# Finer-grained normalise and store of the last batch, and a later first rank product and copy in the opening step

A Trainium2 kernel in raw Bass, reviewed for correctness before it was run.

## The reference

~~~python
import numpy as np
import jax
import jax.numpy as jnp
def _softmax(x, axis=-1):
    return jax.nn.softmax(x, axis=axis)
def _gelu(x):
    return jax.nn.gelu(x, approximate=True)
def _silu(x):
    return jax.nn.silu(x)
def _sigmoid(x):
    return jax.nn.sigmoid(x)
def _layernorm(x, axis=-1, eps=1e-05):
    m = jnp.mean(x, axis=axis, keepdims=True)
    v = jnp.var(x, axis=axis, keepdims=True)
    return (x - m) / jnp.sqrt(v + eps)
def _scatter_add(tgt, idx, src, axis=0):
    return tgt.at[idx].add(src)
def _segment_sum(src, seg, n):
    return jax.ops.segment_sum(src, seg, n)
kernel_name = 'mk_adj_resnorm_d1_adj_r2_5afd79'
def setup_inputs(seed: int=0):
    np.random.seed(seed)
    _w = jnp.asarray
    def _rec_inputs():
        import jax
        import jax.numpy as jnp
        _gk = jax.random.key(seed)
        x = -0.0005146 + 1 * jax.random.normal(jax.random.fold_in(_gk, 1), (8, 1024, 128), jnp.float32)
        _w = (1.0 + jnp.arange(1024, dtype=jnp.float32)) ** (-0.5)
        _w = _w / _w.mean()
        _pij = jnp.clip(0.0078125 * _w[:, None] * _w[None, :], 0.0, 1.0)
        _a = jax.random.uniform(jax.random.fold_in(_gk, 2), (8, 1024, 1024)) < _pij
        adj = _a.astype(jnp.int32)
        return (x, adj)
    x, adj = _rec_inputs()
    def _L0_gnn_setup():
        import jax, jax.numpy as jnp
        import numpy as np
        B, N, C, OUT, S = (4, 1024, 128, 128, 25)
        DENSITY = 0.008
        key = jax.random.key(seed)
        kA, kX, kW = jax.random.split(key, 3)
        A = jax.random.bernoulli(kA, DENSITY, (B, N, N)).astype(jnp.int32)
        X = jax.random.normal(kX, (B, N, C), dtype=jnp.float32)
        W = jax.random.normal(kW, (2 * C, OUT), dtype=jnp.float32) * np.float32(1.0 / np.sqrt(2 * C))
        b = jnp.zeros((OUT,), dtype=jnp.float32)
        return {'A': A, 'X': X, 'W': W, 'b': b}
    _L0_gnn_all = _L0_gnn_setup()
    _L0_gnn_in = {k: v for k, v in _L0_gnn_all.items() if k in ('W', 'b')}
    del _L0_gnn_all
    return {'x': x, 'adj': adj, 'L0_gnn_W': _L0_gnn_in['W'], 'L0_gnn_b': _L0_gnn_in['b']}
def reference(x, adj, L0_gnn_W, L0_gnn_b):
    import jax
    import jax.numpy as jnp
    def _L0_gnn_ref(A, X, W, b):
        import jax, jax.numpy as jnp
        import numpy as np
        B, N, C, OUT, S = (4, 1024, 128, 128, 25)
        DENSITY = 0.008
        mask = A != 0
        neg_inf = jnp.float32(-jnp.inf)
        pri = -jnp.arange(N, dtype=jnp.float32)
        scores = jnp.where(mask, pri, neg_inf)
        vals, idx = jax.lax.top_k(scores, S)
        valid = vals > neg_inf
        feats = jax.vmap(lambda x, i: x[i])(X, idx)
        feats = jnp.where(valid[..., None], feats, neg_inf)
        agg = feats.max(axis=2)
        degree = mask.sum(axis=-1)
        agg = jnp.where((degree <= S)[..., None], jnp.maximum(agg, 0.0), agg)
        h = jnp.concatenate([X, agg], axis=-1)
        out = jax.nn.relu(jnp.einsum('bnf,fo->bno', h, W) + b)
        return out
    x = _layernorm(x + _L0_gnn_ref(adj, x, L0_gnn_W, L0_gnn_b), axis=-1)
    return x
_drawn_inputs = setup_inputs
def setup_inputs(seed=0):
    import zlib
    import numpy as np
    out = dict(_drawn_inputs(seed))
    spreads = {'L0_gnn_b': (0.0, 0.1)}
    factors = {}
    for name, (base, spread) in spreads.items():
        noise = np.random.default_rng([zlib.crc32(name.encode()), seed]).standard_normal(out[name].shape)
        drawn = base * np.exp(spread * noise) if base else spread * noise
        out[name] = jnp.asarray(drawn.astype(out[name].dtype))
    for name, factor in factors.items():
        out[name] = (out[name] * factor).astype(out[name].dtype)
    return out
~~~

## The kernel before

This version passed the check below.

Parts that the change does not touch are left out, as marked.

~~~python
import concourse.bass as bass
from concourse import mybir
from contextlib import ExitStack
F32 = mybir.dt.float32
BF16 = mybir.dt.bfloat16
I32 = mybir.dt.int32
U32 = mybir.dt.uint32
ALU = mybir.AluOpType
ACT = mybir.ActivationFunctionType
AX = mybir.AxisListType
P = 128
K = 25
EPS = 1e-5
BIG = 3.0e38
MARK = 256
RANKS8 = 8
ROUNDS = -(-(K + 1) // RANKS8)
LAST_STEP = 2 * ROUNDS
BANK = 4
PARTS = 3
BANKS = 2
BUFFERS = 3
FRONT = 7
DEPTHS = {1: (12, 7, 6, 6, 6, 5, 5, 5),
# ... lines 25 to 27 left out
DEEPER = 2
TURNS = {1: 0, 3: 1}
LOW = 6
HIGH_BLOCKS = 2
ACT_RANKS = 2
SHARED = {1: (((0, 11), (3, 5), (4, 6), (5, 5), (7, 5)), ((0, 12), (1, 7), (3, 6), (4, 5), (6, 5))),
# ... lines 34 to 36 left out
SHARES = max(len(shared) for shared in SHARED.values())
def banks(depths, shared):
# ... lines 39 to 44 left out
    for run in runs + [tuple((kb, r - 1, 1) for kb, r in slot) for slot in shared]:
        n = run[0][2]
        for bank in filled:
            used = max(piece[3] + piece[2] for piece in bank)
            if used + n <= BANK:
                break
        else:
            bank, used = [], 0
            filled.append(bank)
# ... lines 54 to 58 left out
def groups(depths, shared):
# ... lines 60 to 62 left out
    first = [len(filled) * g // count for g in range(count + 1)]
    return [[(kb, r, n, BANK * h + place) for h, bank in enumerate(filled[first[g]:first[g + 1]])
             for kb, r, n, place in bank] for g in range(count)]
def build(nc, x, adj, W, b, out):
    B, N, C = x.shape
    NT = N // P
    MT = NT - 1
    MAIN = B * MT
    EXTRA = NT * DEEPER // (2 * BANK)
    LEVELS = 2
    VIOLS = NT + 1 + SHARES
    GROUPS = {s: groups(DEPTHS[s], SHARED[s]) for s in range(1, NT)}
    COUNT = {s: len(GROUPS[s]) for s in range(1, NT)}
    FIRST = {s: sum(COUNT[t] for t in range(1, s)) for s in range(1, NT)}
    BATCH_GROUPS = sum(COUNT.values())
    MAX_GROUPS = max(COUNT.values())
    HOTS = {s: DEPTHS[s][0] - ACT_RANKS for s in DEPTHS}
    RANKS = max(d[0] for d in DEPTHS.values())
    assert FRONT == MT
    SLOTS = {s: [max(n + place for kb, r, n, place in group) for group in GROUPS[s]] for s in GROUPS}
    assert all({place + k for kb, r, n, place in group for k in range(n)} == set(range(SLOTS[s][p]))
               for s in GROUPS for p, group in enumerate(GROUPS[s]))
    assert all(sum(piece[2] for group in GROUPS[s] for piece in group) == sum(DEPTHS[s]) for s in GROUPS)
    assert all(d[HIGH_BLOCKS] <= LOW and list(d) == sorted(d, reverse=True) for d in DEPTHS.values())
    KINDS = [[t for t in DEPTHS if DEPTHS[t] == d] for d in sorted(set(DEPTHS.values()), reverse=True)]
# ... lines 88 to 90 left out
    ALIKE = [(min(alike), max(alike)) for alike in ([t for t in SHARED if SHARED[t] == SHARED[a]] for a in (1, 2, 4))]
    REACHES = 1 + sum(len(slot) for a, z in ALIKE for slot in SHARED[a])
    TABLES = 8 + sum(len(runs(DEPTHS[kind[0]])) for kind in KINDS)
# ... lines 94 to 98 left out
    with ctx:
        def sb(name, shape, dt):
            return ctx.enter_context(nc.sbuf_tensor(name, shape, dt))
        def psum(name, shape, dt):
            return ctx.enter_context(nc.psum_tensor(name, shape, dt))
        def sem(name):
            return ctx.enter_context(nc.semaphore(name))
# ... lines 106 to 132 left out
        V = sb("V", [P, 2, MT, NT, P], BF16)
# ... lines 134 to 172 left out
        NV = LEVELS * MT * VIOLS
# ... lines 174 to 211 left out
        s_mean = sem("means_ready")
        s_square = sem("squares_summed")
        s_hot1 = sem("first_rank_onehots_ready")
        s_hot2 = sem("second_rank_onehots_ready")
        s_distance = sem("distances_ready")
        s_std = sem("std_ready")
        s_affine = sem("scale_shift_ready")
        s_norm = sem("normalised")
        s_store = [sem(f"stored{q}") for q in range(2)]
        s_ex = sem("extraction0_step")
        s_adj0 = sem("adj0_loaded")
# ... lines 223 to 244 left out
        ON_VECTOR = (4, 5, 6, 7)
# ... lines 246 to 251 left out
            return max(r + n for kb, r, n, place in GROUPS[s][p])
        def slots_of(q, s, p):
            return pairs[(BATCH_GROUPS * q + FIRST[s] + p) % BUFFERS][:, 0:SLOTS[s][p]]
        PLACES = [(BATCH_GROUPS * q + FIRST[s] + p) % BUFFERS for q in range(2) for s in range(1, NT) for p in range(COUNT[s])]
        def since_last_use(q, s, p):
            g = BATCH_GROUPS * q + FIRST[s] + p
            return next(k for k in range(1, len(PLACES)) if PLACES[g - k] == PLACES[g])
        def picked_two_before(i, q, s):
            return pair_no(i, q, s - 1, 0) if s > 1 else pair_no(i, q, 1, 0) - COUNT[MT]
        def ahead(i, q, s, k):
            t = s - 1 + k
            b = q + t // MT
            i, q, s = i + b // 2, b % 2, t % MT + 1
            return None if isinstance(i, int) and 2 * i + q >= B else (i, q, s)
        SEQUENCE = [*range(1, MT), 0, MT]
        ORDER = {t: SEQUENCE.index(t) for t in range(NT)}
        def run(step):
            for batch in range(B):
                step(batch // 2, batch % 2, batch == B - 1)
        def following(i, q):
            return (i, 1) if q == 0 else (i + 1, 0)
        def preceding(i, q):
            return (i, 0) if q == 1 else (i - 1, 1)
        def is_first(i, q):
            return isinstance(i, int) and i == 0 and q == 0
        block = ctx.enter_context(nc.Block())
        @block.sync
        def _(sp):
            def load_x(i, q):
                sp.dma_start(x_sb[:, q], x_tiles[bass.ds(2 * i + q, 1)].rearrange("a p t c -> p (a t) c")
                             ).then_inc(s_x[q], 16)
            def load_adj(i, q, s):
                sp.dma_start(adj_sb[:, par(q, s)], adj_tiles[bass.ds(2 * NT * i + NT * q + s, 1)]
                             .rearrange("a p n -> p (a n)")).then_inc(s_adj[par(q, s)], 16)
            def transpose_mask(i, q, s):
                n = pos(i, q, s)
                sp.wait_ge(s_mask, n + 1)
                sp.nop(nofuse=True)
                if not (isinstance(n, int) and n < 2):
                    sp.wait_ge(s_Vp, 2 * (n - 1))
                    sp.nop(nofuse=True)
                    sp.wait_ge(s_cnt, n - 1)
                    sp.nop(nofuse=True)
                sp.dma_start_transpose(maskT[:, par(q, s)].rearrange("p (k i) -> p k i", i=P), mask[:, par(q, s)]
                                       ).then_inc(s_mT[par(q, s)], 16)
            def load_adj0(i, q):
                sp.dma_start(g_adj[0][:, :], adj_tiles[bass.ds(2 * NT * i + NT * q, 1)]
                             .rearrange("a p n -> p (a n)")).then_inc(s_adj0, 16)
            def store(i, q):
                sp.wait_ge(s_norm, NT * (2 * i + q + 1))
                sp.dma_start(out_tiles[bass.ds(2 * i + q, 1)].rearrange("a p t c -> p (a t) c"),
                             y_sb[:, q]).then_inc(s_store[q], 16)
            def step(i, q, last):
                ni, nq = following(i, q)
                for s in range(1, NT):
                    to_load = ahead(i, q, s, FRONT + 3)
                    if to_load:
                        sp.wait_ge(s_mask, pos(*to_load) - 1)
                        load_adj(*to_load)
                    to_turn = ahead(i, q, s, FRONT + 1)
                    if to_turn:
                        transpose_mask(*to_turn)
                    if s == 1 and not last:
                        sp.wait_ge(s_ex, LAST_STEP * (2 * i + q) + 1)
                        load_adj0(ni, nq)
                    if s == 2 and not last:
                        if not is_first(i, q):
                            sp.wait_ge(s_y, NT * (2 * i + q))
                        load_x(ni, nq)
                    if s == 1 and not (isinstance(i, int) and i == 0):
                        store(i - 1, q)
            load_adj0(0, 0)
            load_adj(0, 0, 1)
            load_adj(0, 0, 2)
            load_x(0, 0)
            sp.dma_start(w_sb[:, :, :], W.rearrange("(h f) o -> f h o", h=2)).then_inc(s_const, 16)
            for k in range(PARTS):
                sp.dma_start(bias[k:k + 1, :], b.rearrange("(a d) -> a d", a=1)).then_inc(s_bias, 16)
            for n in range(2, FRONT + 3):
                sp.wait_ge(s_mask, n - 1)
                load_adj(*ahead(0, 0, 1, n))
            transpose_mask(*ahead(0, 0, 1, FRONT))
            run(step)
            store(B // 2 - 1, 0)
            for a, z in ((0, MT), (MT, NT)):
                sp.wait_ge(s_norm, NT * (B - 1) + z)
                sp.dma_start(out_tiles[B - 1, :, a:z], y_sb[:, 1, a:z]).then_inc(s_store[1], 16)
            sp.wait_ge(s_store[0], 16 * (B // 2))
            sp.wait_ge(s_store[1], 16 * (B // 2 + 1))
        @block.gpsimd
        def _(pool):
            pool.memset(ident[:, :], 0.0).then_inc(s_ptab, 1)
            pool.memset(iota_work[:, :], 1.0).then_inc(s_ptab, 1)
            pool.iota(falling[:, :], [[-1, N]], base=N, channel_multiplier=0,
                      allow_small_or_imprecise_dtypes=True).then_inc(s_falling, 1)
            pool.memset(ones_row[:, :], 1.0).then_inc(s_tab, 1)
            pool.memset(ones_bf[:, :], 1.0).then_inc(s_tab, 1)
            pool.memset(eps[:, :], EPS).then_inc(s_tab, 1)
            pool.memset(first_bias[:, :], 2.0 - MARK).then_inc(s_tab, 1)
            pool.memset(second_bias[:, :], MARK - 2.0).then_inc(s_tab, 1)
            pool.memset(one[:, :], 1.0).then_inc(s_tab, 1)
            pool.wait_ge(s_ptab, 2)
            pool.affine_select(out=ident[:, :], in_=ident[:, :], compare_op=ALU.not_equal, fill=1.0,
                               base=0, pattern=[[-1, P]], channel_multiplier=1).then_inc(s_ptab, 1)
# ... lines 356 to 389 left out
            GATHER = -(-K // 5)
            def gather0(i, q, s):
                if s == 1:
                    wait(s_idx0, 2 * i + q + 1)
                    if not is_first(i, q):
                        wait(s_g0max, 2 * i + q)
                gather(0, s_g0, range(GATHER * (s - 1), min(GATHER * s, K)))
# ... lines 397 to 429 left out
            def step(i, q, last):
                ni, nq = following(i, q)
                pi, pq = preceding(i, q)
                for s in range(1, NT):
                    if s <= 5:
                        gather0(i, q, s)
                    if s > 1:
                        if s == 2 and not (isinstance(i, int) and i == 0):
                            wait(s_store[q], 16 * i)
                        residual(i, q, s - 1)
                    elif not is_first(i, q):
                        residual(pi, pq, 0)
                        residual(pi, pq, MT)
# ... lines 443 to 468 left out
            for a, z in ALIKE:
                for j, slot in enumerate(SHARED[a]):
                    for kb, r in slot:
                        pool.memset(reach[:, j, a - 1:z, kb], float(r)).then_inc(s_reach, 1)
# ... lines 473 to 478 left out
        def _(act):
            def make_mask(i, q, s):
                n = pos(i, q, s)
                act.wait_ge(s_adj[par(q, s)], 16 * nth(i, q, s))
                if n >= MT + 2:
                    act.wait_ge(s_mT[par(q, s)], 16 * turn_no(n - 2))
                elif n >= 2:
                    act.wait_ge(s_turnp, 2 * (n - 1))
                nc.scalar.activation(mask[:, par(q, s)], adj_sb[:, par(q, s)].bitcast(U32), ACT.Sign).then_inc(s_mask, 1)
            def copy_V(i, q, s, h):
                n = pos(i, q, s)
                act.wait_ge(s_Vp, 2 * n + h + 1)
                if not (isinstance(n, int) and n < 2 * MT):
                    act.wait_ge(s_agg, n - 2 * MT + 1)
                nc.scalar.activation(V[:, q, s - 1, 4 * h:4 * h + 4], p_V[:, :].rearrange("p (b i) -> p b i", i=P),
                                     ACT.Copy).then_inc(s_V, 1)
            def copy_xt(i, q, h):
                act.wait_ge(s_xt, 2 * (2 * i + q) + h + 1)
                if not (isinstance(i, int) and i == 0):
                    act.wait_ge(s_out, MT * (2 * i + q - 1))
                    act.wait_ge(s_out0, 2 * i + q - 1)
                nc.scalar.activation(xt_sb[:, q, 4 * h:4 * h + 4], p_V[:, :].rearrange("p (b i) -> p b i", i=P),
                                     ACT.Copy).then_inc(s_xtc, 1)
            def split_high(i, q):
                act.wait_ge(s_x[q], 16 * (i + 1))
                if not (isinstance(i, int) and i == 0):
                    act.wait_ge(s_agg, MT * (2 * i + q - 1))
                nc.scalar.activation(x_part[:, q, 0], x_sb[:, q], ACT.Copy).then_inc(s_high, 1)
            def split_mid(i, q):
                act.wait_ge(s_rest, NT * (2 * i + q + 1))
                nc.scalar.activation(x_part[:, q, 1], x_rest[:, :, :], ACT.Copy).then_inc(s_mid, 1)
            def first_rank(i, q, s):
                m = pos(i, q, s)
                act.wait_ge(s_V, 2 * m + 2)
                if not (isinstance(m, int) and m < 2):
                    act.wait_ge(s_pair, picked_two_before(i, q, s))
                nc.scalar.activation(hot[:, par(q, s), 0], V[:, q, s - 1], ACT.Relu, bias=first_bias[:, 0:1],
                                     scale=-1.0).then_inc(s_hot1, 1)
            def second_distance(i, q, s):
                m = pos(i, q, s)
                if not (isinstance(m, int) and m == 0):
                    act.wait_ge(s_hot2, m)
                nc.scalar.activation(distance[:, :, :], V[:, q, s - 1], ACT.Square, bias=second_bias[:, 0:1]
                                     ).then_inc(s_distance, 1)
            def second_rank(i, q, s):
                m = pos(i, q, s)
                act.wait_ge(s_distance, m + 1)
                nc.scalar.activation(hot[:, par(q, s), 1], distance[:, :, :], ACT.Relu, bias=one[:, 0:1],
                                     scale=-1.0).then_inc(s_hot2, 1)
            def relu(i, q, t):
                n = NT * (2 * i + q) + ORDER[t]
                if t == 0:
                    act.wait_ge(s_out0, 2 * i + q + 1)
                else:
                    act.wait_ge(s_out, pos(i, q, t) + 1)
                if not (isinstance(n, int) and n < 2):
                    act.wait_ge(s_y, n - 1)
                nc.scalar.activation(relu_sb[:, ORDER[t] % 2], p_out, ACT.Relu).then_inc(s_relu, 1)
            def step(i, q, last):
                ni, nq = following(i, q)
                pi, pq = preceding(i, q)
                for s in range(1, NT):
                    m = pos(i, q, s)
                    nxt = ahead(i, q, s, 1)
                    to_rank, to_mask = ahead(i, q, s, FRONT), ahead(i, q, s, FRONT + 2)
                    if s == 1 and not is_first(i, q):
                        relu(pi, pq, 0)
                    if s == 2 and not is_first(i, q):
                        relu(pi, pq, MT)
                    if nxt:
                        first_rank(*nxt)
                        second_distance(*nxt)
                    if to_rank:
                        copy_V(*to_rank, 0)
                    if nxt:
                        second_rank(*nxt)
                    if to_mask:
                        make_mask(*to_mask)
                    if s > 1:
                        relu(i, q, s - 1)
                    if s in TURNS:
                        copy_xt(i, q, TURNS[s])
                    if s == MT:
                        act.wait_ge(s_agg0t, 2 * i + q + 1)
                        nc.scalar.activation(agg0_t[:, :], p_xt, ACT.Copy).then_inc(s_agg0c, 1)
                    if not is_first(i, q):
                        before = 2 * i + q - 1
                        if s in (2, 3):
                            means(before, pq, range(4 * (s - 2), 4 * (s - 1)))
                        if s in (4, 5):
                            squares(before, pq, range(4 * (s - 4), 4 * (s - 3)))
                        if s == 5:
                            deviation(before, pq)
                    if to_rank:
                        copy_V(*to_rank, 1)
                    if s in (6, 7) and not is_first(i, q):
                        normalise(2 * i + q - 1, pq, range(4 * (s - 6), 4 * (s - 5)))
                    if last and s == MT - 1:
                        means(B - 1, 1, range(0, 4))
                    if last and s == MT:
                        squares(B - 1, 1, range(0, 4))
                    if s == 3 and not last:
                        split_high(ni, nq)
                    if s == 5 and not last:
                        split_mid(ni, nq)
            def means(batch, q, places):
                for k in places:
                    t = SEQUENCE[k]
                    if k == places[0]:
                        act.wait_ge(s_y, NT * batch + places[-1] + 1)
                    nc.scalar.activation(row_work[:, t], y_sb[:, q, t], ACT.Copy, scale=-1.0 / C,
                                         accum_out=mean_neg[:, q, t:t + 1]).then_inc(s_mean, 1)
            def squares(batch, q, places):
                for k in places:
                    t = SEQUENCE[k]
                    if k == places[0]:
                        act.wait_ge(s_mean, NT * batch + places[-1] + 1)
                    nc.scalar.activation(row_work[:, t], y_sb[:, q, t], ACT.Square, bias=mean_neg[:, q, t:t + 1],
                                         accum_out=square_sum[:, q, t:t + 1]).then_inc(s_square, 1)
            def normalise(batch, q, places):
                act.wait_ge(s_affine, batch + 1)
                for k in places:
                    t = SEQUENCE[k]
                    nc.scalar.activation(y_sb[:, q, t], y_sb[:, q, t], ACT.Identity,
                                         bias=shift[:, q, t:t + 1], scale=rstd[:, q, t:t + 1]).then_inc(s_norm, 1)
            def deviation(batch, q, a=0, z=NT):
                act.wait_ge(s_square, NT * batch + z)
                nc.scalar.activation(std[:, q, a:z], square_sum[:, q, a:z], ACT.Sqrt, bias=eps[:, 0:1],
                                     scale=1.0 / C).then_inc(s_std, 1)
            def copy_turned(t, h):
                act.wait_ge(s_turnp, 2 * (t - 1) + h + 1)
                if t > 2:
                    act.wait_ge(s_Vp, 2 * (t - 2))
                    act.wait_ge(s_cnt, t - 2)
                nc.scalar.activation(maskT[:, par(0, t), h * N // 2:(h + 1) * N // 2],
                                     pairs[2][:, BANK * h:BANK * (h + 1)].rearrange("p k i -> p (k i)"),
                                     ACT.Copy).then_inc(s_tcopy[h], 1)
            make_mask(0, 0, 1)
            act.wait_ge(s_ptab, 5)
            nc.scalar.activation(ident_bf[:, :], ident[:, :], ACT.Copy).then_inc(s_tab2, 1)
            nc.scalar.activation(rank_bf[:, :], rank_of[:, :], ACT.Copy).then_inc(s_tab2, 1)
            for t in range(1, MT + 1):
                make_mask(*ahead(0, 0, 1, t))
                copy_turned(t, 0)
                if t not in ON_VECTOR:
                    copy_turned(t, 1)
                if t == 2:
                    split_high(0, 0)
                if t == 3:
                    act.wait_ge(s_tab, TABLES)
                    first_rank(0, 0, 1)
                if t == 4:
                    second_distance(0, 0, 1)
                    split_mid(0, 0)
                if t == 5:
                    second_rank(0, 0, 1)
            make_mask(*ahead(0, 0, 1, MT + 1))
            run(step)
            relu(B // 2 - 1, 1, 0)
            means(B - 1, 1, range(4, MT))
            squares(B - 1, 1, range(4, MT))
            deviation(B - 1, 1, 0, MT)
            relu(B // 2 - 1, 1, MT)
            means(B - 1, 1, range(MT, NT))
            squares(B - 1, 1, range(MT, NT))
            deviation(B - 1, 1, MT, NT)
        @block.vector
        def _(dve):
            def one_hots(i, q, s, ranks):
                u = par(q, s)
                m = pos(i, q, s)
                for r in ranks:
                    if r == ACT_RANKS:
                        if not (isinstance(m, int) and m < 2):
                            dve.wait_ge(s_pair, picked_two_before(i, q, s))
                        dve.wait_ge(s_V, 2 * m + 2)
                    blocks = sum(d > r for d in DEPTHS[s])
                    dst = hot[:, u, r, 0:blocks] if r < LOW else hot_high[:, u, r - LOW, 0:blocks]
                    dve.tensor_scalar(dst, V[:, q, s - 1, 0:blocks], float(r + 1 - MARK), None, ALU.is_equal
                                      ).then_inc(s_hot, 1)
# ... lines 659 to 668 left out
            def extra_reduce(i, q, s):
# ... lines 670 to 675 left out
                dve.tensor_tensor(maxima, maxima, more[:, :, :], ALU.max).then_inc(s_xdone, 1)
            def step_written(batch, st):
                if st > 0:
                    dve.wait_ge(s_ex, LAST_STEP * batch + st)
            def extraction(w, batch, steps, bp, drained=True):
                def after_last(st):
                    if drained:
                        dve.drain()
                for st in steps:
# ... lines 685 to 687 left out
                    elif st < LAST_STEP:
# ... lines 689 to 691 left out
                        if st % 2:
                            ins = dve.max(val, g_score[w][:, :])
                        else:
                            ins = dve.match_replace(g_score[w][:, :], val, g_score[w][:, :], 0.0)
                    else:
                        val, pick = g_val[w], g_pick[w]
                        after_last(st)
# ... lines 699 to 707 left out
                        dve.scalar_tensor_tensor(out=g_idx[w][:, :], in0=pick[:, :], scalar=-1.0,
                                                 in1=row_base[:, bass.ds(batch, 1)].to_broadcast([P, K]),
                                                 op0=ALU.mult, op1=ALU.add
                                                 ).then_inc(s_idx0 if w == 0 else s_fidx, 1)
                        continue
                    if w == 0:
                        ins.then_inc(s_ex, 1)
            def gathered_max(w, bp, signal, steps):
                feat = g_feat[w]
                for st in steps:
# ... lines 718 to 724 left out
                    elif st == 4:
                        dve.tensor_tensor(g_max[w][:, :], feat[:, 0], feat[:, 1], ALU.max
                                          ).then_inc(s_g0max if w == 0 else s_fstep, 1)
                    else:
                        dve.tensor_scalar(g_agg[w][:, :], g_max[w][:, :], g_bound[w][:, bp, 0:1],
                                          g_bound[w][:, bp, 1:2], ALU.max, ALU.mult).then_inc(signal, 1)
# ... lines 731 to 746 left out
            def count_violations(i, q):
                dve.wait_ge(s_cnt, MT * (2 * i + q + 1))
                if not is_first(i, q):
                    dve.wait_ge(s_relu, NT * (2 * i + q) - 1)
                cnt = p_cnt.rearrange("p (o t b) -> p o t b", o=1, b=NT)
                if is_first(i, q):
                    dve.wait_ge(s_reach, REACHES)
                dve.tensor_tensor(reached[:, :, :], p_cnt.rearrange("p (o c) -> p o c", o=1).to_broadcast([P, SHARES, MT * NT]),
# ... lines 755 to 780 left out
            GATHERED = {(6, 0): (0,), (6, 1): (1,), (6, 2): (2, 3), (7, 0): (4, 5)}
            EXTRACT = {1: {4: 0}, 2: {1: 1, 4: 2}, 3: {3: 3}, 4: {3: 4}, 5: {1: 5, 3: 6}, 6: {}, 7: {1: 7, 3: 8}}
            def step(i, q, last):
                ni, nq = following(i, q)
                pi, pq = preceding(i, q)
                begin = is_first(i, q)
                for s in range(1, NT):
                    m = pos(i, q, s)
                    nxt = (i, q, s + 1) if s < MT else None if last else (ni, nq, 1)
                    steps = {} if last else EXTRACT[s]
                    gaps = COUNT[s] - 1
                    for p in range(COUNT[s]):
# ... lines 793 to 795 left out
                        if p == 0:
                            if s > 1:
                                merge(i, q, s - 1)
                            elif not begin:
                                merge(pi, pq, MT)
                        if s == 1 and p == 1:
                            count_violations(i, q)
                        if p == (1 if s > 1 else COUNT[s] - 1):
                            lv = load_level(i, q, s)
                        if (s, p) in GATHERED:
# ... lines 806 to 812 left out
                        if p in steps:
# ... lines 814 to 816 left out
                            extraction(0, 2 * i + q + 1, (steps[p],), nq, False)
                        if p == 0 and s == 6 and not begin:
                            affine(pq, 2 * i + q)
                    with dve.If(lv > 0):
# ... lines 821 to 851 left out
                dve.wait_ge(s_cnt, t - 2)
                dve.tensor_copy(maskT[:, par(0, t), N // 2:], pairs[2][:, BANK:].rearrange("p k i -> p (k i)")
                                ).then_inc(s_tcopy[1], 1)
            for st in range(3):
                first_step(st)
            for t in range(1, MT + 1):
                if t in ON_VECTOR:
                    copy_turned(t)
                if t > 1:
                    first_V(t - 1)
                    first_step(t + 1)
            one_hots(0, 0, 1, range(ACT_RANKS, DEPTHS[1][0]))
            first_V(MT)
            run(step)
            merge(B // 2 - 1, 1, MT)
            for part_no, (a, z) in enumerate(((0, MT), (MT, NT))):
                affine(1, B + part_no, a, z)
                dve.drain()
                for t in range(a, z):
                    dve.tensor_scalar(y_sb[:, 1, t], y_sb[:, 1, t], rstd[:, 1, t:t + 1], shift[:, 1, t:t + 1],
                                      ALU.mult, ALU.add).then_inc(s_norm, 1)
        @block.tensor
        def _(pe):
            def rank_product(i, q, s, h):
                n = pos(i, q, s)
                if h == 0:
                    pe.wait_ge(s_mT[par(q, s)], 16 * turn_no(n))
                pe.wait_ge(s_V, 2 * n + h)
                pe.matmul(p_V[:, :], rank_bf[:, :], maskT[:, par(q, s), h * N // 2:(h + 1) * N // 2],
                          start=True, stop=True).then_inc(s_Vp, 1)
            def count(i, q, s):
                n = pos(i, q, s)
                if s == 1 and not (isinstance(n, int) and n < 1):
                    pe.wait_ge(s_viol, 2 * i + q)
# ... lines 886 to 892 left out
            def pick(dst, q, kb, one_hot, signal=None, first=True, final=True):
                for part_no in range(PARTS):
                    last = pe.matmul(dst, x_part[:, q, part_no, kb], one_hot, start=(first and part_no == 0),
                                     stop=(final and part_no == PARTS - 1))
                if signal is not None:
                    last.then_inc(signal, 1)
            def pick_group(i, q, s, p):
# ... lines 900 to 910 left out
                pieces = GROUPS[s][p]
                for k, (kb, r, n, place) in enumerate(pieces):
                    one_hot = hot[:, u, r:r + n, kb] if r < LOW else hot_high[:, u, r - LOW:r - LOW + n, kb]
                    pick(slots_of(q, s, p)[:, place:place + n], q, kb, one_hot, s_pair if k == len(pieces) - 1 else None,
                         first=k == 0 or pieces[k - 1][3] != place,
                         final=k == len(pieces) - 1 or pieces[k + 1][3] != place)
            def extra_level(i, q, s):
                pe.wait_ge(s_hotx, pos(i, q, s) + 1)
                each = NT // EXTRA
                for p in range(EXTRA):
                    pe.wait_ge(s_used, pair_no(i, q, s, COUNT[s]))
                    dst = pairs[p][:, 0:2 * BANK].rearrange("f (k r) i -> f k r i", r=DEEPER)
                    for j in range(each):
                        kb = each * p + j
                        pick(dst[:, j], q, kb, hotx[:, :, kb], s_xpair if j == each - 1 else None)
            def turn_features(i, q, h):
                for t in range(4 * h, 4 * h + 4):
                    for part_no in range(PARTS):
                        last = pe.matmul(p_V[:, (t % 4) * P:(t % 4 + 1) * P], x_part[:, q, part_no, t], ident_bf[:, :],
                                         start=(part_no == 0), stop=(part_no == PARTS - 1))
                last.then_inc(s_xt, 1)
            def linear(xt, agg, signal):
# ... lines 933 to 941 left out
                pe.wait_ge(s_xtc, 2 * (2 * i + q) + s // 4 + 1)
                pe.wait_ge(s_agg, m + 1)
                linear(xt_sb[:, q, s], agg_t[:, par(q, s)], s_out)
            def violations(i, q):
                pe.wait_ge(s_viol, 2 * i + q + 1)
                pe.matmul(p_viol, ones_bf[:, :], viol[:, :, :, :].rearrange("p l t b -> p (l t b)"), start=True, stop=True).then_inc(s_vp, 1)
            def step(i, q, last):
                pi, pq = preceding(i, q)
                begin = is_first(i, q)
                for s in range(1, NT):
                    m = pos(i, q, s)
                    to_rank = ahead(i, q, s, FRONT)
                    copied = 2 * pos(*to_rank) + 2 if to_rank else 2 * MAIN
                    if s == 1:
                        pe.wait_ge(s_split, NT * (2 * i + q + 1))
                    pick_group(i, q, s, 0)
                    if to_rank:
                        rank_product(*to_rank, 0)
                    pick_group(i, q, s, 1)
                    if s > 1 and to_rank:
                        out_free(i, q, ORDER[s - 1])
                        count(*to_rank)
                    pick_group(i, q, s, 2)
                    if s > 1:
                        linear_main(i, q, s - 1)
                    if s in (*TURNS, MT):
                        pe.wait_ge(s_V, copied - 1 if to_rank else copied)
                    if s in TURNS:
                        turn_features(i, q, TURNS[s])
                    if s == MT:
                        pe.wait_ge(s_agg0, 2 * i + q + 1)
                        pe.transpose(p_xt, g_agg[0][:, :], ident[:, :]).then_inc(s_agg0t, 1)
                    if COUNT[s] > 3:
                        pick_group(i, q, s, 3)
                    if s in TURNS:
                        pe.wait_ge(s_xtc, 2 * (2 * i + q) + TURNS[s] + 1)
                    if s == MT:
                        pe.wait_ge(s_agg0c, 2 * i + q + 1)
                    if s == 1:
                        violations(i, q)
                    if to_rank:
                        rank_product(*to_rank, 1)
                    for p in range(4, COUNT[s]):
                        pick_group(i, q, s, p)
                    if s == 1:
                        pe.wait_ge(s_level, 2 * i + q + 1)
                        if not begin:
                            out_free(i, q, -1)
                        if to_rank:
                            count(*to_rank)
                        if not begin:
                            linear_main(pi, pq, MT)
                        pe.nop(nofuse=True)
                    if s == MT:
                        out_free(i, q, ORDER[0])
                        linear(xt_sb[:, q, 0], agg0_t[:, :], s_out0)
                    lv = pe.value_load(level[0:1, q, s - 1:s], min_val=0, max_val=LEVELS)
                    with pe.If(lv > 0):
                        with pe.If(lv < LEVELS):
                            extra_level(i, q, s)
# ... lines 1002 to 1037 left out
def kernel(x, adj, L0_gnn_W, L0_gnn_b):
# ... lines 1039 to 1043 left out
    for name, a in (("x", x), ("adj", adj), ("W", L0_gnn_W), ("b", L0_gnn_b)):
        a = np.ascontiguousarray(a)
        arrays["in_" + name] = a
        args.append(nc.dram_tensor("in_" + name, a.shape, mybir.dt.from_np(a.dtype), kind="ExternalInput").ap())
    out = nc.dram_tensor("out", x.shape, F32, kind="ExternalOutput").ap()
# ... lines 1049 to 1052 left out
~~~

## The change

The change shortens both ends of the pipeline. In the last batch, the layer norm no longer waits for seven tiles at once: tiles 1 to 4 get their standard deviation, scale and shift, and normalisation early, then tiles 5, 6 and 0, then tile 7, and the output leaves in four DMAs instead of two. In the very first step, the rank product that needs the first DMA-transposed mask, and the ScalarE copy of its result, move behind the feature turn and the early pick groups. TensorE and ScalarE then have work to do while that transpose is in flight.

~~~diff
--- before.py
+++ after.py
@@ -263,8 +263,9 @@
             b = q + t // MT
             i, q, s = i + b // 2, b % 2, t % MT + 1
             return None if isinstance(i, int) and 2 * i + q >= B else (i, q, s)
         SEQUENCE = [*range(1, MT), 0, MT]
+        HALF = 4
         ORDER = {t: SEQUENCE.index(t) for t in range(NT)}
         def run(step):
             for batch in range(B):
                 step(batch // 2, batch % 2, batch == B - 1)
@@ -332,13 +333,13 @@
                 load_adj(*ahead(0, 0, 1, n))
             transpose_mask(*ahead(0, 0, 1, FRONT))
             run(step)
             store(B // 2 - 1, 0)
-            for a, z in ((0, MT), (MT, NT)):
-                sp.wait_ge(s_norm, NT * (B - 1) + z)
+            for done, a, z in ((HALF, 1, HALF + 1), (MT - 1, HALF + 1, MT), (MT, 0, 1), (NT, MT, NT)):
+                sp.wait_ge(s_norm, NT * (B - 1) + done)
                 sp.dma_start(out_tiles[B - 1, :, a:z], y_sb[:, 1, a:z]).then_inc(s_store[1], 16)
             sp.wait_ge(s_store[0], 16 * (B // 2))
-            sp.wait_ge(s_store[1], 16 * (B // 2 + 1))
+            sp.wait_ge(s_store[1], 16 * (B // 2 + 3))
         @block.gpsimd
         def _(pool):
             pool.memset(ident[:, :], 0.0).then_inc(s_ptab, 1)
             pool.memset(iota_work[:, :], 1.0).then_inc(s_ptab, 1)
@@ -547,9 +548,10 @@
                         relu(pi, pq, MT)
                     if nxt:
                         first_rank(*nxt)
                         second_distance(*nxt)
-                    if to_rank:
+                    late = is_first(i, q) and s == 1
+                    if to_rank and not late:
                         copy_V(*to_rank, 0)
                     if nxt:
                         second_rank(*nxt)
                     if to_mask:
@@ -568,16 +570,19 @@
                         if s in (4, 5):
                             squares(before, pq, range(4 * (s - 4), 4 * (s - 3)))
                         if s == 5:
                             deviation(before, pq)
+                    if late:
+                        copy_V(*to_rank, 0)
                     if to_rank:
                         copy_V(*to_rank, 1)
                     if s in (6, 7) and not is_first(i, q):
                         normalise(2 * i + q - 1, pq, range(4 * (s - 6), 4 * (s - 5)))
                     if last and s == MT - 1:
                         means(B - 1, 1, range(0, 4))
                     if last and s == MT:
-                        squares(B - 1, 1, range(0, 4))
+                        squares(B - 1, 1, range(0, HALF))
+                        deviation(B - 1, 1, 1, HALF + 1, HALF)
                     if s == 3 and not last:
                         split_high(ni, nq)
                     if s == 5 and not last:
                         split_mid(ni, nq)
@@ -600,10 +605,10 @@
                 for k in places:
                     t = SEQUENCE[k]
                     nc.scalar.activation(y_sb[:, q, t], y_sb[:, q, t], ACT.Identity,
                                          bias=shift[:, q, t:t + 1], scale=rstd[:, q, t:t + 1]).then_inc(s_norm, 1)
-            def deviation(batch, q, a=0, z=NT):
-                act.wait_ge(s_square, NT * batch + z)
+            def deviation(batch, q, a=0, z=NT, places=NT):
+                act.wait_ge(s_square, NT * batch + places)
                 nc.scalar.activation(std[:, q, a:z], square_sum[:, q, a:z], ACT.Sqrt, bias=eps[:, 0:1],
                                      scale=1.0 / C).then_inc(s_std, 1)
             def copy_turned(t, h):
                 act.wait_ge(s_turnp, 2 * (t - 1) + h + 1)
@@ -634,12 +639,12 @@
                     second_rank(0, 0, 1)
             make_mask(*ahead(0, 0, 1, MT + 1))
             run(step)
             relu(B // 2 - 1, 1, 0)
-            means(B - 1, 1, range(4, MT))
-            squares(B - 1, 1, range(4, MT))
-            deviation(B - 1, 1, 0, MT)
+            means(B - 1, 1, range(HALF, MT))
             relu(B // 2 - 1, 1, MT)
+            squares(B - 1, 1, range(HALF, MT))
+            deviation(B - 1, 1, 0, MT, MT)
             means(B - 1, 1, range(MT, NT))
             squares(B - 1, 1, range(MT, NT))
             deviation(B - 1, 1, MT, NT)
         @block.vector
@@ -863,12 +868,12 @@
             one_hots(0, 0, 1, range(ACT_RANKS, DEPTHS[1][0]))
             first_V(MT)
             run(step)
             merge(B // 2 - 1, 1, MT)
-            for part_no, (a, z) in enumerate(((0, MT), (MT, NT))):
+            for part_no, (a, z, tiles) in enumerate(((1, HALF + 1, SEQUENCE[0:HALF]), (0, MT, SEQUENCE[HALF:MT]), (MT, NT, [MT]))):
                 affine(1, B + part_no, a, z)
                 dve.drain()
-                for t in range(a, z):
+                for t in tiles:
                     dve.tensor_scalar(y_sb[:, 1, t], y_sb[:, 1, t], rstd[:, 1, t:t + 1], shift[:, 1, t:t + 1],
                                       ALU.mult, ALU.add).then_inc(s_norm, 1)
         @block.tensor
         def _(pe):
@@ -953,19 +958,20 @@
                     to_rank = ahead(i, q, s, FRONT)
                     copied = 2 * pos(*to_rank) + 2 if to_rank else 2 * MAIN
                     if s == 1:
                         pe.wait_ge(s_split, NT * (2 * i + q + 1))
+                    late = begin and s == 1
                     pick_group(i, q, s, 0)
-                    if to_rank:
+                    if to_rank and not late:
                         rank_product(*to_rank, 0)
                     pick_group(i, q, s, 1)
                     if s > 1 and to_rank:
                         out_free(i, q, ORDER[s - 1])
                         count(*to_rank)
                     pick_group(i, q, s, 2)
                     if s > 1:
                         linear_main(i, q, s - 1)
-                    if s in (*TURNS, MT):
+                    if s in (*TURNS, MT) and not late:
                         pe.wait_ge(s_V, copied - 1 if to_rank else copied)
                     if s in TURNS:
                         turn_features(i, q, TURNS[s])
                     if s == MT:
@@ -979,11 +985,13 @@
                         pe.wait_ge(s_agg0c, 2 * i + q + 1)
                     if s == 1:
                         violations(i, q)
                     if to_rank:
-                        rank_product(*to_rank, 1)
+                        rank_product(*to_rank, 0 if late else 1)
                     for p in range(4, COUNT[s]):
                         pick_group(i, q, s, p)
+                    if late:
+                        rank_product(*to_rank, 1)
                     if s == 1:
                         pe.wait_ge(s_level, 2 * i + q + 1)
                         if not begin:
                             out_free(i, q, -1)
~~~

## The check

The check is the build for the chip, then a run in the instruction-level simulator with its race detector on. The run must end, and the outputs must be finite and agree with the reference within bounds. The ways it can end:

A. it passes
B. a data race: two accesses to the same memory (SBUF, PSUM or DRAM) that nothing orders, a PSUM bank conflict among them
C. a semaphore race: a wait that different increments can meet, or an increment or clear that is not ordered with a wait and can change what the wait sees
D. deadlock or hang: instructions wait on each other for ever, whether the build finds the cycle, the simulator stops, or the run times out
E. NaN or inf turns up in an output or on the way
F. wrong values: finite, but they differ from the reference by more than the check allows
G. a read of memory that was never written or still holds another tile's data, or an access out of bounds
H. the build refuses the kernel: no space, an operand or instruction that the hardware rules do not allow, or a check of the builder such as low-precision accumulation
I. the chip stops the program with an error

## The review, before the run

**Store counts.** `s_store[1]` gets three stores from the loop (`store(i - 1, q)` for i = 1..3) and four from the tail. That is 7, and the final wait is `16 * (B // 2 + 3)` = 16·7. The `done` values 4, 6, 7, 8 match the VectorE order 1,2,3,4 | 5,6,0 | 7 and the slices 1:5, 5:7, 0:1, 7:8. Every tile is stored once. Safe.

**`s_std` and `s_norm`.** Seven loop deviations plus three in the tail give 8, 9, 10, which matches `affine(1, B + part_no, a, z)`. The last ScalarE `normalise` precedes the first tail `deviation` in program order, so VectorE's `s_norm` increments start above 56. Safe.

**`s_mean`, `s_square`, `s_y`.** The first tail deviation waits for 56+4 and the second for 56+7. The means for range(4, 7) wait for `s_y` ≥ 63. `relu(..., MT)` needs `s_out` ≥ 56, hence `merge(B // 2 - 1, 1, MT)`. That merge comes before any tail affine on VectorE, so there is no cycle.

**`y_sb`.** VectorE rewrites tiles 1..4 in place after ScalarE's squares of them, through `s_square` and then `s_std`. Later means and squares touch other tiles. Safe.

**Opening step.** `to_rank` is position 7. TensorE now runs the turn into `p_V`, waits for `s_xtc` ≥ 1, runs violations, then product 0 (`s_V` ≥ 14), groups 4 and up, and product 1 (`s_V` ≥ 15). ScalarE runs `copy_xt`, copy 0, copy 1. The orders agree. The old wait for `s_V` ≥ 15 would have hung here, so skipping it is necessary.

In the printed lines, the skip leaves `turn_features` without the `s_V` ≥ 14 wait that the earlier `rank_product` used to supply. If the hidden prologue drains `p_V` in `first_V(MT)`, the turn could overwrite it early. If the prologue uses `pairs`, it is harmless. This is a secondary suspicion.

**`std`, the place that deserves the least trust.** The old tail used column ranges 0:7 and 7:8, which are disjoint. The new tail has ScalarE write `std[:, 1, 1:5]` in `deviation(B - 1, 1, 1, HALF + 1, HALF)`. It then writes `std[:, 1, 0:7]` in `deviation(B - 1, 1, 0, MT, MT)`. Columns 1..4 are written twice.

Between the two writes, VectorE's `affine(1, B, 1, 5)` must read `std[:, 1, 1:5]` to form `rstd`. `s_std` orders the first write before that read. For the second write to be safe, ScalarE must wait for something VectorE signals after the read.

ScalarE's waits from the first tail deviation to the second are `s_out0`, `s_y`, `s_out`, `s_mean` and `s_square`. The latest VectorE event behind any of them is `s_agg` from the last merge, and VectorE issues that merge before this affine.

In the loop the edge exists: `normalise` waits for `s_affine` before the next `deviation` into the same half. The tail normalises on VectorE, so ScalarE never waits for `s_affine` there. VectorE's read and ScalarE's second write of columns 1..4 are therefore unordered.

The second write stores the same numbers, since `square_sum` is unchanged, so the output would probably still agree. A detector that follows ordering rather than values still reports it.

**`rstd` and `shift`.** The second affine also rewrites columns 1..4 after four `tensor_scalar` instructions that read them, with no visible drain between. This is one in-order engine, so it is weaker evidence.

**Numerics.** Formulas, eps and scale are unchanged. `square_sum[:, 1, 0:7]` is complete at 56+7.

Chances: A 17%, B 75%, C 2%, D 3%, E 0.5%, F 1%, G 1%, H 0.5%, I 0%.

Forecast: B

## The result

The version failed with a data race.

~~~text
RaceCondition: Single-core race (core 0)
WRITE(std) without proper synchronization with prior op READ(std) which is DVE instruction #942, but this WRITE is only synchronized with DVE instructions through #941.
Prior Instruction I-15519 : DVE Reciprocal wait:S[std_ready]>=8 out=[dt.float32@rstd_set+9:[[16, 128], [1, 4]]] in=[dt.float32@std_set+9:[[16, 128], [1, 4]]] 
Current Instruction I-9571 : ACT Activation wait:S[squares_summed]>=63 out=[dt.float32@std_set+8:[[16, 128], [1, 7]]] in=[dt.float32@square_sum_set+8:[[16, 128], [1, 7]], dt.float32@eps_set:[[1, 128], [1, 1]], 0.0078125, 0] func=ActivationFunctionType.Sqrt  update:S[std_ready]++1
~~~

## The repair

A later version passed the same check. Against the failing version:

~~~diff
--- before.py
+++ after.py
@@ -637,18 +637,19 @@
                     split_mid(0, 0)
                 if t == 5:
                     second_rank(0, 0, 1)
             make_mask(*ahead(0, 0, 1, MT + 1))
             run(step)
             relu(B // 2 - 1, 1, 0)
             means(B - 1, 1, range(HALF, MT))
             relu(B // 2 - 1, 1, MT)
             squares(B - 1, 1, range(HALF, MT))
+            act.wait_ge(s_affine, B)
             deviation(B - 1, 1, 0, MT, MT)
             means(B - 1, 1, range(MT, NT))
             squares(B - 1, 1, range(MT, NT))
             deviation(B - 1, 1, MT, NT)
         @block.vector
         def _(dve):
             def one_hots(i, q, s, ranks):
                 u = par(q, s)
                 m = pos(i, q, s)
@@ -863,22 +864,23 @@
                 if t in ON_VECTOR:
                     copy_turned(t)
                 if t > 1:
                     first_V(t - 1)
                     first_step(t + 1)
             one_hots(0, 0, 1, range(ACT_RANKS, DEPTHS[1][0]))
             first_V(MT)
             run(step)
             merge(B // 2 - 1, 1, MT)
-            for part_no, (a, z, tiles) in enumerate(((1, HALF + 1, SEQUENCE[0:HALF]), (0, MT, SEQUENCE[HALF:MT]), (MT, NT, [MT]))):
-                affine(1, B + part_no, a, z)
+            for part_no, tiles in enumerate((((1, HALF + 1),), ((HALF + 1, MT), (0, 1)), ((MT, NT),))):
+                for a, z in tiles:
+                    affine(1, B + part_no, a, z)
                 dve.drain()
-                for t in tiles:
+                for t in [t for a, z in tiles for t in range(a, z)]:
                     dve.tensor_scalar(y_sb[:, 1, t], y_sb[:, 1, t], rstd[:, 1, t:t + 1], shift[:, 1, t:t + 1],
                                       ALU.mult, ALU.add).then_inc(s_norm, 1)
         @block.tensor
         def _(pe):
             def rank_product(i, q, s, h):
                 n = pos(i, q, s)
                 if h == 0:
                     pe.wait_ge(s_mT[par(q, s)], 16 * turn_no(n))
                 pe.wait_ge(s_V, 2 * n + h)
~~~

## Which parts matter

Each of these was run through the same check:

- only the part of the repair at lines 646 to 646 (from `deviation(B - 1, 1, 0, MT, MT)`) of the failing version: failed with a data race ("RaceCondition: Single-core race (core 0) / WRITE(rstd) without proper synchronization with prior op READ(rstd) which is DVE instruction #944, but this WRITE is only synchronized with DVE instructions through #943. / Prior Instruction I-15524 : DVE TensorScalarPtr out=[dt.float32@y_sb_set+1152:[[2048, 128], [1, 128]]] in=[dt.float32@y_sb_set+1152:[[2048, 128], [1, 128]], dt.float32@rstd_set+9:[[16, 128], [1, 1]], dt.float32@shift_set+9:[[16, 128], [1, 1]]] op0=AluOpType.mult reverse0=False op1=AluOpType.add reverse1=False apply_transpose=False is_tensor_s")
- only the part of the repair at lines 872 to 875 (from `for part_no, (a, z, tiles) in enumerate(((1, HALF + 1, SEQUENCE[0:HALF`) of the failing version: failed with a data race, as before

## Why

**The fault.** The old tail split its statistics into disjoint columns, 0:7 and 7:8. The new tail splits the tiles three ways, but the second part keeps the range 0:7, which contains the first part's columns 1:5. ScalarE's statistics write and VectorE's affine both carry that overlap.

**The reported race, on `std`.** In the last step, at `s == MT`, ScalarE runs `deviation(B - 1, 1, 1, HALF + 1, HALF)`. It writes columns 1 to 4 and brings `s_std` to 8, after seven loop deviations. VectorE's `affine(1, B + part_no, a, z)` with `part_no` 0 waits for 8. Its Reciprocal reads those four columns, which is the prior instruction in the message: `wait:S[std_ready]>=8`, at `std_set+9`, width 4. The offset 9 is 8 for the second half plus column 1.

After `run(step)`, ScalarE reaches `deviation(B - 1, 1, 0, MT, MT)`. It waits for 56 + 7 = 63 squares and writes seven columns from `std_set+8`. This is the current instruction in the message.

Between the two deviations ScalarE waits on `s_out0`, `s_y`, `s_out`, `s_mean` and `s_square`. The latest VectorE work behind these is what feeds the last `relu`, through the final merge, and that stands before the affine in VectorE's program. This fits the checker's account: ordered through #941, while the read is #942.

**A second race behind it, on `rstd`.** The second affine, over 0:7, rewrites `rstd` columns 1 to 4. The first part's `tensor_scalar` instructions read those columns, and no semaphore orders those reads before the rewrite. With only `act.wait_ge(s_affine, B)` added, the run fails there. The read is at `rstd_set+9` and the data at `y_sb_set+1152`, which is 1024 + 128, tile 1 of half 1. Here the known order goes up to #943, and the read is #944.

**The repair.** `act.wait_ge(s_affine, B)` makes ScalarE wait for the eighth affine signal. Seven come from the loop, so the eighth is the first tail affine. It adds a real order between the Reciprocal and the rewrite of `std`. It cannot close a cycle with that affine, because the deviation that the affine waits for stands earlier in ScalarE's program.

The VectorE hunk makes the second part call affine on 5:7 and 0:1. Columns 1 to 4 of `rstd` are no longer rewritten, so the conflicting access is gone.

The runs show that both parts are needed. The wait alone fails on `rstd`. The VectorE hunk alone fails as before, because ScalarE still writes `std` 0:7 with no wait. Both parts cure their race and neither hides it. ScalarE's second deviation still recomputes columns 1 to 4 needlessly. Writing only 5:7 and 0:1 there, with the `s_std` counts adjusted, should remove the need for the wait (not run).

The opening-step reordering, the four stores and their counts stayed as they were in the passing version, so they are not at fault.

**Not settled.** The body of `affine` is left out, so which of its instructions raises `s_affine` is inferred from the numbers. Whether `shift` would have been reported next is unknown.

## On a chip

Wrong output on a chip looks unlikely but was not run: `square_sum` columns 1 to 4 do not change between the two deviations, so the second write to `std` stores the values already there. For `rstd` the message shows a Reciprocal whose one input is `std`, so its second write should store the same values too; the rest of affine, `shift` included, is left out. This rests on the code and the message alone; for `std` the missing order between the two engines is real, and its harmlessness would come from the equal values.

## The review in hindsight

The forecast was right, and the review named the exact pair of instructions. The deciding step was to list ScalarE's waits between the two tail deviations and find that the latest VectorE event behind any of them is `s_agg` from the last merge, which VectorE issues before this affine. The comparison with the loop, where `normalise` supplies the `s_affine` edge, also pointed to the wait that the repair later added.

One real flaw is the paragraph on `rstd` and `shift`. It saw that the second affine rewrites columns 1 to 4 after the `tensor_scalar` reads, then ranked it low with "This is one in-order engine, so it is weaker evidence." The run with only the ScalarE wait failed on exactly that write after read. The checker asks for an order between two VectorE instructions too, and the printed loop showed none: its `dve.drain()` stands between each affine and that part's `tensor_scalar` instructions, not between those and the next affine.

The secondary suspicion about `p_V` in the opening step came to nothing. The passing version keeps that code unchanged.

## What to carry to other kernels

When a stage is split into finer parts, write out the column range of each part for every buffer it writes, and check that the ranges are still disjoint. A range such as 0:7 kept beside a new 1:5 is a second write that needs its own order after the first part's readers, even where it stores the same values. When work moves from one engine to another in a tail, look for the wait that the loop version supplied along the way. Look also at reads followed by writes on one engine: program order alone did not satisfy this checker.
